# A change to a kernel

A Trainium2 kernel in raw Bass. Each change is traced through the code before it is run; then its result is given, and at the end why.

## The inputs

From the reference program:

~~~python
kernel_name = 'mk_early_fusion_d1_tok_img512_r4_613f12'
~~~

The reference program's inputs, by name, type and shape:

~~~text
x: float32 [16, 1, 128, 128]
txt: float32 [16, 512, 128]
L0_tok_W1_w: float32 [128, 256]
L0_tok_W1_b: float32 [128]
L0_tok_W1_sw: float32 [128, 256]
L0_tok_W1_sb: float32 [128]
L0_tok_W2_w: float32 [128, 256]
L0_tok_W2_b: float32 [128]
L0_tok_W2_sw: float32 [128, 256]
L0_tok_W2_sb: float32 [128]
L0_tok_W3_w: float32 [128, 128]
L0_tok_W3_b: float32 [128]
L0_tok_eps_in1: float32 [256]
L0_tok_eps_out1: float32 [128]
L0_tok_eps_in2: float32 [256]
L0_tok_eps_out2: float32 [128]
L0_attn_qkv_w: float32 [384, 128]
L0_attn_qkv_b: float32 [384]
L0_attn_out_w: float32 [128, 128]
L0_attn_out_b: float32 [128]
L0_attn_decay_w: float32 [8, 128]
L0_attn_decay_b: float32 [8]
L0_attn_norm_scale: float32 [128]
L0_ffn_Wa: float32 [3, 160, 160]
L0_ffn_ba: float32 [3, 160]
L0_ffn_Ws: float32 [3, 160, 160]
L0_ffn_bs: float32 [3, 160]
~~~

## The kernel

This version passes the check below. Parts that the changes do not touch are left out, as marked.

~~~python
from contextlib import ExitStack
import numpy as np
import concourse.bass as bass
from concourse import mybir
F32 = mybir.dt.float32
BF16 = mybir.dt.bfloat16
ALU = mybir.AluOpType
ACT = mybir.ActivationFunctionType
P = 128
BATCHES = 16
PAIRS = BATCHES // 2
D = 128
H = 8
E = D // H
C = 64
TEXT = 512
CHUNKS = (C + TEXT) // C
TILES = 3
GROUPS = CHUNKS // TILES
GT = TILES * P
VD = D + H
W1E = E + 1
SV = H * W1E
H_RING = 2 * GROUPS
PIX = 256
LN_EPS = 1e-5
RMS_EPS = 1e-8
DEN_EPS = 1e-6 * E ** 0.5
CST = {"U": (0, P), "ones": (P, P), "ident": (2 * P, P), "mask": (3 * P, C), "blocks": (3 * P + C, SV),
       "pos": (3 * P + C + SV, P)}
CST_N = 3 * P + C + SV + P
WTS = {"wq": (0, D), "wk": (D, D), "wvd": (2 * D, VD), "wo": (2 * D + VD, D), "w3": (3 * D + VD, D)}
WTS_N = 4 * D + VD
COL = {n: i for i, n in enumerate(["bq", "bk", "b1", "sb1", "eo1", "b2", "sb2", "eo2",
                                   "ei1a", "ei1b", "ei2a", "ei2b"])}
ROW = {"vd": (0, VD), "o": (VD, D), "w3": (VD + D, D), "ns": (VD + 2 * D, D), "eo1": (VD + 3 * D, D),
       "eo2": (VD + 4 * D, D)}
ROW_N = VD + 5 * D
def build(nc, txt, patches, cst_in, wts_in, noisy_w, noisy_sw, cols_in, rows_in, out):
    with ExitStack() as ctx:
        def sb(name, shape, dt=F32):
            return ctx.enter_context(nc.sbuf_tensor(name, shape, dt))
        def ps(name, shape):
            return ctx.enter_context(nc.psum_tensor(name, shape, F32))
        def sem(name):
            return ctx.enter_context(nc.semaphore(name))
        cst = sb("cst", [P, CST_N])
        wts = sb("wts", [P, WTS_N])
        w12 = sb("w12", [P, 4, D])
        sw12 = sb("sw12", [P, 4, D])
        nz12 = sb("nz12", [P, 4, D])
        cols = sb("cols", [P, len(COL)])
        rows = sb("rows", [P, ROW_N])
        pix = sb("pix", [P, 2, BATCHES * C])
        cst_of = {n: cst[:, a:a + w] for n, (a, w) in CST.items()}
        w_of = {n: wts[:, a:a + w] for n, (a, w) in WTS.items()}
        row_of = {n: rows[:, a:a + w] for n, (a, w) in ROW.items()}
        col = {n: cols[:, i:i + 1] for n, i in COL.items()}
        roots = sb("roots", [P, 6 + 2 * D])
        rootn = sb("rootn", [P, 6 + 2 * D])
        noise = sb("noise", [P, 6 + 2 * D])
        epsv = sb("epsv", [P, 6 + 2 * D])
        bias12 = sb("bias12", [P, 2])
        minus_half = sb("minus_half", [P, TILES])
        ones_b = sb("ones_b", [P, P], BF16)
        BR = VD + 2 * D
        part = [sb(f"part{i}", [P, BR], BF16) for i in range(3)]
# ... lines 68 to 80 stand in the diff
        stat = ring("stat", [P, TILES, 6])
        mv = ring("mv", [P, TILES, 2])
        ve = ring("ve", [P, 2, TILES])
        rn = ring("rn", [P, 2, TILES])
        xn = ring("xn", [P, TILES, D])
        xT = ring("xT", [P, GT])
        eq = ring("eq", [P, GT])
        rq = ring("rq", [P, GT])
        ek = ring("ek", [P, GT])
        rk = ring("rk", [P, GT])
        q = ring("q", [P, GT])
        k = ring("k", [P, GT])
        qbd = ring("qbd", [P, H, GT])
        ez = ring("ez", [P, TILES, H])
        eu = ring("eu", [P, TILES, H])
        er = ring("er", [P, TILES, H])
        lam = ring("lam", [P, TILES, H])
        L = ring("L", [P, TILES, H])
        before = ring("before", [P, TILES, H])
        cc = ring("cc", [P, TILES, H])
        vp = ring("vp", [P, TILES, H, W1E])
        ktok = ring("ktok", [P, TILES, D])
        A = ring("A", [P, H, C])
        S = ring("S", [P, 2, SV])
        den = ring("den", [P, H])
        rden = ring("rden", [P, H])
# ... lines 107 to 111 left out
        ms = ring("ms", [P, TILES])
        rr = ring("rr", [P, TILES])
        tt = ring("tt", [P, TILES, D])
        h2 = ring("h2", [P, TILES, D])
        stat2 = ring("stat2", [P, TILES, 6])
        mv2 = ring("mv2", [P, TILES, 2])
        ve2 = ring("ve2", [P, 2, TILES])
# ... lines 119 to 121 left out
        bankX = ps("bankX", [P, 512])
        bankT = ps("bankT", [P, 512])
        bankV = ps("bankV", [P, 512])
        bankS = [ps("bankS0", [P, 512]), ps("bankS1", [P, 512])]
        state = ps("state", [P, 2, 512])
        bankO = ps("bankO", [P, 512])
        xT_ps = bankX[:, 0:GT]
        k_ps = bankX[:, 0:GT]
        q_ps = bankX[:, 0:GT]
        kt_ps = bankX[:, 0:GT]
        v_ps = bankV[:, 0:TILES * VD].rearrange("p (t n) -> p t n", t=TILES)
        cum_ps = bankV[:, TILES * VD:TILES * VD + TILES * H]
# ... lines 134 to 139 stand in the diff
        s_set = sem("set_dve")
# ... lines 141 to 150 stand in the diff
            sem(n) for n in ("xT_product", "xT_copied", "q_product", "k_product", "q_exp", "k_exp", "q_ready",
                             "k_ready"))
        s_qbd = [sem(f"q_blocks{g}") for g in range(GROUPS)]
        s_vps, s_ez, s_lam, s_L, s_before, s_cum, s_clip, s_dk, s_vp, s_ktps, s_kt = (
            sem(n) for n in ("v_product", "decay_exp", "lam_steps", "log_decay", "before_steps", "cum_product",
                             "clipped", "dk_ready", "vp_ready", "ktok_product", "ktok_copied"))
        s_sc, s_A, s_nd, s_on, s_st, s_S, s_oTps, s_oT, s_ops, s_osq = (
            sem(n) for n in ("scores_ready", "A_masked", "sums_ready", "norm_steps", "state_added", "state_copied",
                             "oT_product", "oT_copied", "o_product", "o_read"))
        s_ms, s_rr, s_t, s_h2, s_st2, s_rn2, s_y = (
            sem(n) for n in ("mean_square", "rms_inverse", "scaled", "h2_ready", "stat2_steps", "rn2_steps",
                             "y_ready"))
        s_out = [sem(f"stored{g}") for g in range(GROUPS)]
        text = txt.rearrange("b (c l) d -> b l c d", l=C)
        final = out.rearrange("b (c l) d -> b l c d", l=C)
        block = ctx.enter_context(nc.Block())
        def at(p, g):
            return p + g // GROUPS, g % GROUPS, GROUPS * p + g
        def over_steps(eng, step):
            step(0, 0, -2, True, False, False, False)
# ... lines 171 to 187 stand in the diff
        def wait_apart(eng, *waits):
            waits = [(s, v if isinstance(v, int) else eng.to_reg(v)) for s, v in waits]
            eng.wait_ge(cst_in_sem, 16)
            for s, v in waits:
                wait(eng, s, v)
        @block.sync
        def _(sp):
            sp.dma_start(rows[:], rows_in[0:1, :].broadcast_to([P, ROW_N])).then_inc(rows_sem, 16)
            sp.dma_start(cols[:], cols_in).then_inc(rows_sem, 16)
            sp.dma_start(w12[:], noisy_w).then_inc(n_sem, 16)
            sp.dma_start(sw12[:], noisy_sw).then_inc(n_sem, 16)
            sp.dma_start(pix[:], patches).then_inc(pix_sem, 16)
            sp.dma_start(wts[:], wts_in).then_inc(wts_sem, 16)
            sp.dma_start(cst[:], cst_in).then_inc(cst_in_sem, 16)
            def load(p, odd, g):
                pp, r, _ = at(p, g)
                slot = h_slot(odd, g)
                c0 = TILES * r
                j0 = 1 if r == 0 else 0
                for half in (0, 1):
                    sp.dma_start(h[slot][half * C:half * C + C, j0:TILES, :],
                                 text[2 * pp + half][:, c0 + j0 - 1:c0 + TILES - 1, :]).then_inc(s_hload[slot], 16)
            for g in range(GROUPS):
                load(0, 0, g)
            def step(p, odd, g, ahead, new, cur, old):
                if new:
                    pn, rn_, n = at(p, g + 1)
                    wait_apart(sp, (s_q, n + 1), (s_sc, TILES * (n - 2)))
                    if isinstance(n, int) and n < GROUPS:
                        sp.wait_ge(s_zero, 1)
                    for hd in range(H):
                        sp.dma_start(qbd[rn_][E * hd:E * hd + E, hd, :],
                                     q[rn_][E * hd:E * hd + E, :]).then_inc(s_qbd[rn_], 16)
                if cur and (ahead and not (isinstance(p, int) and p == PAIRS - 1)):
                    wait_apart(sp, (s_h2, at(p, g - 3)[2] + 1))
                    load(p, odd, g + 3)
                if old:
                    pm, r, m = at(p, g - 1)
                    wait_apart(sp, (s_y, m + 1))
                    for half in (0, 1):
                        sp.dma_start(final[2 * pm + half][:, TILES * r:TILES * r + TILES, :],
                                     y[r][half * C:half * C + C]).then_inc(s_out[r], 16)
            over_steps(sp, step)
            for r in range(GROUPS):
# ... lines 232 to 256 stand in the diff
                pc, r, c = at(p, g)
                _, mr, m = at(p, g - 1)
                def scores(pair, c, r, j):
                    t = TILES * r + j
                    T = TILES * c + j
                    if j == 0:
                        pe.wait_ge(s_k, c + 1)
                        pe.wait_ge(s_qbd[r], 16 * H * (pair + 1))
                    wait(pe, s_A, T if t == 0 else T - 1)
                    for half in (0, 1):
                        x0 = P * j + C * half
                        mm = pe.matmul(bankS[t % 2][C * half:C * half + C, :], k[r][:, x0:x0 + C],
                                       qbd[r][:, :, x0:x0 + C], start=True, stop=True)
                    mm.then_inc(s_sc, 1)
                def turn(c, r, j):
                    T = TILES * c + j
                    pe.wait_ge(s_on, 3 * T + 3)
                    wait(pe, s_osq, T)
                    pe.transpose(oT_ps, on[j][:, :], cst_of["ident"]).then_inc(s_oTps, 1)
                def attend(c, r, j):
                    T = TILES * c + j
                    first = r == 0 and j == 0
                    if not first:
                        wait(pe, s_S, T)
                    wait_apart(pe, (s_A, T + 1), (s_on, 3 * T))
                    for half in (0, 1):
                        x0 = P * j + C * half
                        dst = nd_ps[C * half:C * half + C]
                        if not first:
                            pe.matmul(dst, q[r][:, x0:x0 + C], S[j][:, half, :], start=True, stop=False,
                                      skip_group_check=True)
                    for hd in range(H):
                        for half in (0, 1):
                            rows_ = slice(C * half, C * half + C)
                            mm = pe.matmul(nd_ps[rows_, W1E * hd:W1E * hd + W1E], A[j][rows_, hd, :],
                                           vp[r][rows_, j, hd, :], start=(first and hd == 0), stop=(hd == H - 1),
                                           skip_group_check=True)
                    mm.then_inc(s_nd, 1)
                def project(c, r, j):
                    T = TILES * c + j
                    pe.wait_ge(s_oT, T + 1)
                    pe.matmul(o_ps, ones_b[:, :], bias_o[:, 0, :], start=True, stop=False)
                    pe.matmul(o_ps, oT[j][:, :], w_of["wo"], start=False, stop=True).then_inc(s_ops, 1)
                def add_state(c, r, j):
                    T = TILES * c + j
                    if j == 0:
                        pe.wait_ge(s_kt, c + 1)
                        pe.wait_ge(s_vp, c + 1)
                    wait(pe, s_S, T)
                    for half in (0, 1):
                        rows_ = slice(C * half, C * half + C)
                        mm = pe.matmul(state[:, half, 0:SV], ktok[r][rows_, j, :], vp[r][rows_, j, :, :],
                                       start=(r == 0 and j == 0), stop=True, skip_group_check=True)
                    mm.then_inc(s_st, 1)
                if new:
                    pe.wait_ge(s_ln, 3 * n + 3)
                    wait(pe, s_kt, n)
                    for j in range(TILES):
                        mm = pe.transpose(xT_ps[:, P * j:P * j + P], xn[nr][:, j, :], cst_of["ident"])
                    mm.then_inc(s_xTps, 1)
# ... lines 317 to 331 stand in the diff
                    turn(c, r, 0)
                if new:
                    wait(pe, s_vp, n)
                    pe.matmul(bankV[:, 0:TILES * VD], ones_b[:, :], bias_vd[:, :, :], start=True, stop=False,
                              skip_group_check=True)
                    for j in range(TILES):
                        mm = pe.matmul(v_ps[:, j, :], xT[nr][:, P * j:P * j + P], w_of["wvd"], start=False,
                                       stop=(j == TILES - 1), skip_group_check=True)
                    mm.then_inc(s_vps, 1)
# ... lines 341 to 353 stand in the diff
                    pe.matmul(cum_ps, cst_of["ones"], before[nr][:, :, :], start=False, stop=True).then_inc(s_cum, 1)
                if cur:
                    project(c, r, 1)
                if new:
                    pe.wait_ge(s_k, n + 1)
                    for j in range(TILES):
                        mm = pe.transpose(kt_ps[:, P * j:P * j + P], k[nr][:, P * j:P * j + P], cst_of["ident"])
                    mm.then_inc(s_ktps, 1)
                    scores(pn, n, nr, 0)
            over_steps(pe, step)
        @block.scalar
        def _(act):
            act.wait_ge(s_root, 1)
# ... lines 367 to 375 stand in the diff
                _, mr, m = at(p, g - 1)
                def copy_turned(c, j):
                    act.wait_ge(s_oTps, TILES * c + j + 1)
                    act.activation(oT[j][:, :], oT_ps, ACT.Copy).then_inc(s_oT, 1)
                def read_o(c, r, j):
                    act.wait_ge(s_ops, TILES * c + j + 1)
                    act.activation(o[r][:, j, :], o_ps, ACT.Copy)
                    act.activation(sq[j][:, :], o_ps, ACT.Square, accum_out=ss[r][:, j:j + 1]).then_inc(s_osq, 1)
# ... lines 384 to 410 stand in the diff
                    act.activation(vp[nr][:, :, :, E], cc[nr][:, :, :], ACT.Exp, scale=-1.0).then_inc(s_dk, 1)
                if cur:
                    read_o(c, r, 1)
                if new:
                    act.wait_ge(s_ktps, n + 1)
                    act.activation(ktok[nr][:, :, :], kt_ps.rearrange("p (t n) -> p t n", t=TILES),
                                   ACT.Copy).then_inc(s_kt, 1)
            over_steps(act, step)
        @block.vector
        def _(dve):
            dve.wait_ge(rows_sem, 32)
            steps = [0]
            def link(ins):
                steps[0] += 1
                ins.then_inc(s_set, 1)
                dve.wait_ge(s_set, steps[0])
            dve.tensor_copy(epsv[:, 0:1], col["eo1"])
            dve.tensor_copy(epsv[:, 1:2], col["eo2"])
            dve.tensor_copy(epsv[:, 2:6], cols[:, COL["ei1a"]:COL["ei1a"] + 4])
# ... lines 430 to 435 stand in the diff
            link(dve.tensor_copy(part[1][:, :], rest[0][:, :]))
            link(dve.tensor_tensor(rest[1][:, :], rest[0][:, :], part[1][:, :], ALU.subtract))
            link(dve.tensor_copy(part[2][:, :], rest[1][:, :]))
            dve.memset(ones_b[:, :], 1.0)
            dve.memset(bias_vd[:, :, :], 0.0)
            link(dve.memset(bias_o[:, :, :], 0.0))
            for i in range(3):
                rw = slice(32 * i, 32 * i + 1)
                for j in range(TILES):
# ... lines 445 to 487 stand in the diff
                pc, r, c = at(p, g)
                _, mr, m = at(p, g - 1)
                def mask(c, r, j):
                    t = TILES * r + j
                    dve.wait_ge(s_sc, TILES * c + j + 1)
                    dve.tensor_tensor(A[j][:, :, :], bankS[t % 2][:, :].rearrange("p (h l) -> p h l", h=H),
                                      cst_of["mask"][:, None, :].broadcast_to([P, H, C]), ALU.mult).then_inc(s_A, 1)
                def norm(c, r, j):
                    T = TILES * c + j
                    nd = nd_ps.rearrange("p (h e) -> p h e", h=H)
                    dve.wait_ge(s_nd, T + 1)
                    dve.scalar_tensor_tensor(den[j][:, :], vp[r][:, j, :, E], DEN_EPS, nd[:, :, E], ALU.mult,
                                             ALU.add).then_inc(s_on, 1)
                    dve.wait_ge(s_on, 3 * T + 1)
                    dve.reciprocal(rden[j][:, :], den[j][:, :]).then_inc(s_on, 1)
                    dve.wait_ge(s_on, 3 * T + 2)
                    dve.tensor_tensor(on[j][:, :].rearrange("p (h e) -> p h e", h=H), nd[:, :, 0:E],
                                      rden[j][:, :, None].broadcast_to([P, H, E]), ALU.mult).then_inc(s_on, 1)
                def copy_state(c, r, j):
                    dve.wait_ge(s_st, TILES * c + j + 1)
                    dve.tensor_tensor(S[(j + 1) % TILES][:, :, :], state[:, :, 0:SV],
                                      cst_of["blocks"][:, None, :].broadcast_to([P, 2, SV]), ALU.mult).then_inc(s_S, 1)
                def statistics(stat, mv, ve, s, n, src, eps):
                    for j in range(TILES):
                        ins = dve.bn_stats(stat[:, j, :], src[:, j, :])
                    ins.then_inc(s, 1)
                    wait_apart(dve, (s, 3 * n + 1))
                    for j in range(TILES):
                        ins = dve.bn_aggr(mv[:, j, :], stat[:, j, :])
                    ins.then_inc(s, 1)
                    dve.wait_ge(s, 3 * n + 2)
                    dve.tensor_scalar(ve[:, 0, :], mv[:, :, 1], eps, None, ALU.add)
                    dve.tensor_scalar(ve[:, 1, :], mv[:, :, 0], -1.0, None, ALU.mult).then_inc(s, 1)
# ... lines 521 to 538 stand in the diff
                        ins = dve.scalar_tensor_tensor(tt[mr][:, j, :], o[mr][:, j, :], rr[mr][:, j:j + 1],
                                                       row_of["ns"], ALU.mult, ALU.mult)
                    ins.then_inc(s_t, 1)
                if new:
                    dve.wait_ge(s_ez, n + 1)
                    dve.tensor_scalar(eu[nr][:, :, :], ez[nr][:, :, :], 1.0, None, ALU.add).then_inc(s_lam, 1)
                    dve.wait_ge(s_lam, 3 * n + 1)
                    dve.reciprocal(er[nr][:, :, :], eu[nr][:, :, :]).then_inc(s_lam, 1)
                    dve.wait_ge(s_lam, 3 * n + 2)
                    dve.tensor_scalar(lam[nr][:, :, :], er[nr][:, :, :], 0.1, 0.9, ALU.mult, ALU.add).then_inc(s_lam, 1)
                if cur:
# ... lines 550 to 558 stand in the diff
                    else:
                        dve.tensor_tensor(before[nr][:, 0, :], before[nr - 1][:, TILES - 1, :], L[nr - 1][:, TILES - 1, :],
                                          ALU.add).then_inc(s_before, 1)
                    for j in range(1, TILES):
# ... lines 563 to 590 stand in the diff
            for r in range(GROUPS):
                ins = pool.memset(qbd[r][:, :, :], 0.0)
# ... lines 593 to 612 stand in the diff
                    pool.wait_ge(s_ln, 3 * a + 1)
                    pool.tensor_tensor(rn[ar][:, 1, :], ve[ar][:, 1, :], rn[ar][:, 0, :], ALU.mult).then_inc(s_ln, 1)
                    wait_apart(pool, (s_ln, 3 * a + 2))
                    for j in range(TILES):
# ... lines 617 to 622 stand in the diff
                    pool.wait_ge(s_rn2, 3 * m + 1)
                    pool.tensor_tensor(rn2[mr][:, 1, :], ve2[mr][:, 1, :], rn2[mr][:, 0, :], ALU.mult).then_inc(s_rn2, 1)
                    pool.tensor_scalar(sc2[mr][:, :], rn2[mr][:, 0, :], 1.0, None, ALU.add).then_inc(s_rn2, 1)
                if old:
                    wait_apart(pool, (s_rn2, 3 * m + 3), (s_out[mr], 32 * pm))
                    for j in range(TILES):
                        ins = pool.tensor_scalar(y[mr][:, j, :], h2[mr][:, j, :], sc2[mr][:, j:j + 1],
                                                 rn2[mr][:, 1, j:j + 1], ALU.mult, ALU.add)
                    ins.then_inc(s_y, 1)
            over_steps(pool, step)
    return nc
def _constants():
# ... lines 635 to 640 left out
    blocks = ((s[:, None] // E) == (np.arange(SV)[None, :] // W1E)).astype(np.float32)
    div = np.exp(np.arange(0, D, 2, dtype=np.float32) * np.float32(-np.log(10000.0) / D)).astype(np.float32)
    ang = np.arange(C, dtype=np.float32)[:, None] * div
    pos = np.stack([np.sin(ang), np.cos(ang)], axis=-1).reshape(C, D).astype(np.float32)
    return np.concatenate([U, ones, ident, mask, blocks, np.concatenate([pos, pos])], axis=1)
def kernel(**inputs):
# ... lines 647 to 658 left out
    cols = np.stack([qkv_b[0:D], qkv_b[D:2 * D], w("tok_W1_b"), w("tok_W1_sb"), w("tok_eps_out1"), w("tok_W2_b"),
# ... lines 660 to 663 left out
    arrays = {"txt": a["txt"], "patches": x, "constants": _constants(), "weights": wts, "noisy_w": noisy_w,
              "noisy_sw": noisy_sw, "columns": cols, "rows": rows}
# ... lines 666 to 675 left out
~~~

## The check

Each version is built for the chip and then run in the instruction-level simulator with its race detector on. The run must end, and the outputs must be finite and agree with the reference within bounds. A version can fail by a data race, a semaphore race, a deadlock, NaN or inf, wrong values, a read of memory that it has not written, or a refusal by the build. The simulator fills memory that was never written with NaN and refuses most reads of bytes that still belong to an earlier tile.

## Change 1, to the kernel above

~~~diff
--- before.py
+++ after.py
@@ -68,13 +68,17 @@
         rest = [sb(f"rest{i}", [P, BR]) for i in range(2)]
         bias_vd = sb("bias_vd", [P, TILES, VD], BF16)
         bias_o = sb("bias_o", [P, 2, D], BF16)
-        ge = sb("ge", [P, 512])
-        gl = sb("gl", [P, 512])
-        gn = sb("gn", [P, 512])
-        gr = sb("gr", [P, 512])
-        gm = sb("gm", [P, 512])
-        u = sb("u", [P, 2, 512])
-        himg = sb("himg", [P, PAIRS, D])
+        IMG = 2 * P
+        gate = sb("gate", [P, IMG])
+        inner = sb("inner", [P, IMG])
+        clamped = sb("clamped", [P, IMG])
+        expg = sb("expg", [P, IMG])
+        num = sb("num", [P, IMG])
+        below = sb("below", [P, IMG])
+        inv = sb("inv", [P, IMG])
+        ratio = sb("ratio", [P, IMG])
+        gated = sb("gated", [P, IMG])
+        u = sb("u", [P, IMG])
         def ring(name, shape, dt=F32):
             return [sb(f"{name}{g}", shape, dt) for g in range(GROUPS)]
         h = [sb(f"h{i}", [P, TILES, D]) for i in range(H_RING)]
@@ -134,6 +138,9 @@
         nd_ps = bankO[:, 0:SV]
         oT_ps = bankT[:, 0:D]
         o_ps = bankT[:, D:2 * D]
+        gate_ps = bankT[:, 0:IMG]
+        inner_ps = bankT[:, IMG:2 * IMG]
+        himg_ps = bankT[:, 0:IMG]
         cst_in_sem, wts_sem, n_sem, rows_sem, pix_sem = (
             sem(n) for n in ("cst_loaded", "wts_loaded", "noisy_loaded", "rows_loaded", "pix_loaded"))
         s_zero = sem("zeroed")
@@ -141,10 +148,9 @@
         s_root = sem("rooted")
         s_noise = sem("noisy_ready")
         s_bias = sem("bias_parts")
-        s_gps, s_ge, s_u, s_hps, s_himg, s_gd = (
-            sem(n) for n in ("gate_product", "gate_exp", "u_ready", "himg_product", "himg_ready", "gate_dve"))
+        s_gps, s_ge, s_hps, s_himg, s_gd = (
+            sem(n) for n in ("gate_product", "gate_exp", "himg_product", "himg_ready", "gate_steps"))
         s_hload = [sem(f"h_loaded{i}") for i in range(H_RING)]
-        s_himgc = sem("himg_copied")
         s_stat = sem("stat_steps")
         s_ln = sem("ln_steps")
         s_xTps, s_xT, s_qps, s_kps, s_qer, s_ker, s_q, s_k = (
@@ -171,17 +177,25 @@
             step(0, 0, -1, True, True, False, False)
             for g in range(GROUPS):
                 step(0, 0, g, True, True, True, g > 0)
-            with eng.Fori(0, (PAIRS - 2) // 2) as turn:
+            with eng.Fori(0, (PAIRS - 4) // 2) as turn:
                 for i in range(2):
                     for g in range(GROUPS):
                         step(2 * turn + (1 + i), 1 - i, g, True, True, True, True)
+            for p in (PAIRS - 3, PAIRS - 2):
+                for g in range(GROUPS):
+                    step(p, p % 2, g, True, True, True, True)
             for g in range(GROUPS):
                 step(PAIRS - 1, 1, g, g + 2 < GROUPS, g + 1 < GROUPS, True, True)
             step(PAIRS - 1, 1, GROUPS, False, False, False, True)
         def odd_at(odd, g):
             return (odd + g // GROUPS) % 2
+        GATE = 9
         def h_slot(odd, g):
             return (GROUPS * odd + g) % H_RING
+        def gate_here(p, g):
+            return g == GROUPS - 1 and not (isinstance(p, int) and p >= PAIRS - 2)
+        def h_here(p):
+            return not (isinstance(p, int) and p in (0, PAIRS - 1))
         def wait(eng, s, value):
             if not isinstance(value, int) or value > 0:
                 eng.wait_ge(s, value)
@@ -232,25 +246,23 @@
                 sp.wait_ge(s_out[r], 32 * PAIRS)
         @block.tensor
         def _(pe):
+            def image_gate(x0, n):
+                for dst, layer in ((gate_ps, 0), (inner_ps, 1)):
+                    for kt in range(2):
+                        mm = pe.matmul(dst[:, 0:n], w12[:, 2 * layer + kt, :], x0(kt), start=(kt == 0), stop=(kt == 1))
+                mm.then_inc(s_gps, 1)
+            def image_h(turn, n):
+                pe.wait_ge(s_gd, GATE * turn + GATE)
+                for x0 in range(0, n, P):
+                    pe.matmul(himg_ps[:, x0:x0 + P], ones_b[:, :], bias_o[:, 1, :], start=True, stop=False)
+                    mm = pe.matmul(himg_ps[:, x0:x0 + P], u[:, x0:x0 + P], w_of["w3"], start=False, stop=True)
+                mm.then_inc(s_hps, 1)
             pe.wait_ge(s_noise, 1)
             pe.wait_ge(pix_sem, 16)
-            for n in range(2):
-                if n:
-                    pe.wait_ge(s_u, 1)
-                for layer, bank in ((0, bankX), (1, bankT)):
-                    for kt in range(2):
-                        mm = pe.matmul(bank[:, :], w12[:, 2 * layer + kt, :], pix[:, kt, 512 * n:512 * n + 512],
-                                       start=(kt == 0), stop=(kt == 1))
-                mm.then_inc(s_gps, 1)
+            image_gate(lambda kt: pix[:, kt, 0:IMG], IMG)
             pe.wait_ge(s_bias, 1)
             pe.wait_ge(wts_sem, 16)
-            for pr in range(PAIRS):
-                if pr % 4 == 0:
-                    pe.wait_ge(s_u, pr // 4 + 1)
-                dst = bankS[pr // 4][:, P * (pr % 4):P * (pr % 4) + P]
-                pe.matmul(dst, ones_b[:, :], bias_o[:, 1, :], start=True, stop=False)
-                mm = pe.matmul(dst, u[:, pr // 4, P * (pr % 4):P * (pr % 4) + P], w_of["w3"], start=False, stop=True)
-            mm.then_inc(s_hps, 1)
+            image_h(0, IMG)
             pe.wait_ge(cst_in_sem, 16)
             def step(p, odd, g, ahead, new, cur, old):
                 pn, nr, n = at(p, g + 1)
@@ -317,15 +329,18 @@
                 if cur:
                     scores(pc, c, r, 1)
                     add_state(c, r, 0)
-                if old:
-                    turn(m, mr, TILES - 1)
-                if cur:
-                    attend(c, r, 0)
-                if old:
-                    project(m, mr, TILES - 1)
                 if new:
                     pe.wait_ge(s_xT, n + 1)
                     pe.matmul(q_ps, w_of["wq"], xT[nr][:, :], start=True, stop=True).then_inc(s_qps, 1)
+                if old:
+                    turn(m, mr, TILES - 1)
+                if cur:
+                    attend(c, r, 0)
+                if old:
+                    project(m, mr, TILES - 1)
+                if new:
+                    pe.wait_ge(s_qer, n + 1)
+                    pe.matmul(k_ps, w_of["wk"], xT[nr][:, :], start=True, stop=True).then_inc(s_kps, 1)
                 if cur:
                     scores(pc, c, r, 2)
                     add_state(c, r, 1)
@@ -341,13 +356,23 @@
                 if cur:
                     attend(c, r, 1)
                     project(c, r, 0)
-                if new:
-                    pe.wait_ge(s_qer, n + 1)
-                    pe.matmul(k_ps, w_of["wk"], xT[nr][:, :], start=True, stop=True).then_inc(s_kps, 1)
                 if cur:
                     add_state(c, r, 2)
-                    turn(c, r, 1)
+                    if gate_here(p, g):
+                        pe.wait_ge(s_osq, TILES * c + 1)
+                        image_gate(lambda kt: pix[:, kt, bass.ds(P * (p + 2), P)], P)
+                    elif g == 0 and h_here(p):
+                        pe.wait_ge(s_osq, TILES * c + 1)
+                        image_h(p, P)
+                    else:
+                        turn(c, r, 1)
                     attend(c, r, 2)
+                    if gate_here(p, g):
+                        pe.wait_ge(s_gd, GATE * (p + 1) + 2)
+                        turn(c, r, 1)
+                    elif g == 0 and h_here(p):
+                        pe.wait_ge(s_himg, p + 1)
+                        turn(c, r, 1)
                 if new:
                     pe.wait_ge(s_before, 3 * n + 3)
                     pe.matmul(cum_ps, cst_of["U"], L[nr][:, :, :], start=True, stop=False)
@@ -367,9 +392,10 @@
             act.activation(roots[:, :], roots[:, :], ACT.Sqrt)
             act.activation(rootn[:, :], rootn[:, :], ACT.Sqrt).then_inc(s_root, 1)
             act.preload_act_table_set("natural_log_exp_and_others")
-            for n in range(2):
-                act.wait_ge(s_gd, 7 * n + 2)
-                act.activation(ge[:, :], ge[:, :], ACT.Exp).then_inc(s_ge, 1)
+            def image_exp(turn, n):
+                act.wait_ge(s_gd, GATE * turn + 3)
+                act.activation(expg[:, 0:n], clamped[:, 0:n], ACT.Exp).then_inc(s_ge, 1)
+            image_exp(0, IMG)
             def step(p, odd, g, ahead, new, cur, old):
                 pn, nr, n = at(p, g + 1)
                 pc, r, c = at(p, g)
@@ -384,27 +410,29 @@
                 if new:
                     act.wait_ge(s_xTps, n + 1)
                     act.activation(xT[nr][:, :], xT_ps, ACT.Copy).then_inc(s_xT, 1)
-                if old:
-                    copy_turned(m, TILES - 1)
-                    read_o(m, mr, TILES - 1)
-                if new:
                     act.wait_ge(s_qps, n + 1)
                     act.activation(eq[nr][:, :], q_ps, ACT.Exp, bias=col["bq"])
                     act.activation(rq[nr][:, :], q_ps, ACT.Relu, bias=col["bq"]).then_inc(s_qer, 1)
-                if cur:
-                    copy_turned(c, 0)
-                if new:
-                    act.wait_ge(s_vps, n + 1)
-                    act.activation(ez[nr][:, :, :], v_ps[:, :, D:VD], ACT.Exp, scale=-1.0).then_inc(s_ez, 1)
-                if cur:
-                    read_o(c, r, 0)
+                if old:
+                    copy_turned(m, TILES - 1)
+                    read_o(m, mr, TILES - 1)
                 if new:
                     act.wait_ge(s_kps, n + 1)
                     act.activation(ek[nr][:, :], k_ps, ACT.Exp, bias=col["bk"])
                     act.activation(rk[nr][:, :], k_ps, ACT.Relu, bias=col["bk"]).then_inc(s_ker, 1)
+                if cur:
+                    copy_turned(c, 0)
+                if new:
+                    act.wait_ge(s_vps, n + 1)
+                    act.activation(ez[nr][:, :, :], v_ps[:, :, D:VD], ACT.Exp, scale=-1.0).then_inc(s_ez, 1)
+                if cur:
+                    read_o(c, r, 0)
+                if new:
                     act.wait_ge(s_lam, 3 * n + 3)
                     act.activation(L[nr][:, :, :], lam[nr][:, :, :], ACT.Ln).then_inc(s_L, 1)
                 if cur:
+                    if gate_here(p, g):
+                        image_exp(p + 1, P)
                     copy_turned(c, 1)
                 if new:
                     act.wait_ge(s_clip, n + 1)
@@ -430,6 +458,19 @@
             link(dve.tensor_copy(epsv[:, 6:], rows[:, ROW["eo1"][0]:ROW["eo1"][0] + 2 * D]))
             dve.tensor_scalar(roots[:, :], epsv[:, :], 0.0, None, ALU.max)
             dve.tensor_scalar(rootn[:, :], epsv[:, :], -1.0, 0.0, ALU.mult, ALU.max).then_inc(s_root, 1)
+            dve.wait_ge(s_root, 2)
+            link(dve.tensor_tensor(noise[:, :], roots[:, :], rootn[:, :], ALU.subtract))
+            dve.wait_ge(n_sem, 32)
+            for layer in range(2):
+                eo = noise[:, 6 + D * layer:6 + D * layer + D]
+                for kt in range(2):
+                    i = 2 * layer + kt
+                    dve.scalar_tensor_tensor(nz12[:, i, :], eo, noise[:, 2 + i:3 + i], sw12[:, i, :], ALU.mult, ALU.mult)
+                bias_cols = cols[:, COL["b1"] + 3 * layer:COL["b1"] + 3 * layer + 2]
+                ins = dve.scalar_tensor_tensor(bias12[:, layer:layer + 1], noise[:, layer:layer + 1], bias_cols[:, 1:2],
+                                               bias_cols[:, 0:1], ALU.mult, ALU.add)
+            link(ins)
+            dve.tensor_tensor(w12[:, :, :], w12[:, :, :], nz12[:, :, :], ALU.add).then_inc(s_noise, 1)
             full = rows[:, 0:BR]
             link(dve.tensor_copy(part[0][:, :], full))
             link(dve.tensor_tensor(rest[0][:, :], full, part[0][:, :], ALU.subtract))
@@ -445,43 +486,31 @@
                     dve.tensor_copy(bias_vd[rw, j, :], part[i][rw, 0:VD])
                 ins = dve.tensor_copy(bias_o[rw, :, :], part[i][rw, VD:BR].rearrange("p (t n) -> p t n", t=2))
             ins.then_inc(s_bias, 1)
-            dve.wait_ge(s_root, 2)
-            link(dve.tensor_tensor(noise[:, :], roots[:, :], rootn[:, :], ALU.subtract))
-            dve.wait_ge(n_sem, 32)
-            for layer in range(2):
-                eo = noise[:, 6 + D * layer:6 + D * layer + D]
-                for kt in range(2):
-                    i = 2 * layer + kt
-                    dve.scalar_tensor_tensor(nz12[:, i, :], eo, noise[:, 2 + i:3 + i], sw12[:, i, :], ALU.mult, ALU.mult)
-                bias_cols = cols[:, COL["b1"] + 3 * layer:COL["b1"] + 3 * layer + 2]
-                ins = dve.scalar_tensor_tensor(bias12[:, layer:layer + 1], noise[:, layer:layer + 1], bias_cols[:, 1:2],
-                                               bias_cols[:, 0:1], ALU.mult, ALU.add)
-            link(ins)
-            dve.tensor_tensor(w12[:, :, :], w12[:, :, :], nz12[:, :, :], ALU.add).then_inc(s_noise, 1)
-            for n in range(2):
-                a = 7 * n
-                dve.wait_ge(s_gps, n + 1)
-                dve.tensor_scalar(gl[:, :], bankX[:, :], bias12[:, 0:1], None, ALU.add).then_inc(s_gd, 1)
-                dve.wait_ge(s_gd, a + 1)
-                dve.tensor_scalar(ge[:, :], gl[:, :], 20.0, None, ALU.min).then_inc(s_gd, 1)
-                dve.wait_ge(s_ge, n + 1)
-                dve.scalar_tensor_tensor(gn[:, :], ge[:, :], 2.0, ge[:, :], ALU.add, ALU.mult).then_inc(s_gd, 1)
-                dve.wait_ge(s_gd, a + 3)
-                dve.tensor_scalar(gr[:, :], gn[:, :], 2.0, None, ALU.add).then_inc(s_gd, 1)
+            def image_reads(turn, n):
+                dve.wait_ge(s_gps, turn + 1)
+                dve.tensor_scalar(gate[:, 0:n], gate_ps[:, 0:n], bias12[:, 0:1], None, ALU.add).then_inc(s_gd, 1)
+                dve.tensor_scalar(inner[:, 0:n], inner_ps[:, 0:n], bias12[:, 1:2], None, ALU.add).then_inc(s_gd, 1)
+                dve.wait_ge(s_gd, GATE * turn + 1)
+                dve.tensor_scalar(clamped[:, 0:n], gate[:, 0:n], 20.0, None, ALU.min).then_inc(s_gd, 1)
+            def image_u(turn, n):
+                a = GATE * turn
+                dve.wait_ge(s_ge, turn + 1)
+                dve.scalar_tensor_tensor(num[:, 0:n], expg[:, 0:n], 2.0, expg[:, 0:n], ALU.add, ALU.mult).then_inc(s_gd, 1)
                 dve.wait_ge(s_gd, a + 4)
-                dve.reciprocal(gm[:, :], gr[:, :]).then_inc(s_gd, 1)
+                dve.tensor_scalar(below[:, 0:n], num[:, 0:n], 2.0, None, ALU.add).then_inc(s_gd, 1)
                 dve.wait_ge(s_gd, a + 5)
-                dve.tensor_tensor(gn[:, :], gn[:, :], gm[:, :], ALU.mult).then_inc(s_gd, 1)
+                dve.reciprocal(inv[:, 0:n], below[:, 0:n]).then_inc(s_gd, 1)
+                dve.tensor_tensor(gated[:, 0:n], gate[:, 0:n], inner[:, 0:n], ALU.mult).then_inc(s_gd, 1)
                 dve.wait_ge(s_gd, a + 6)
-                dve.tensor_tensor(gl[:, :], gl[:, :], gn[:, :], ALU.mult).then_inc(s_gd, 1)
-                dve.wait_ge(s_gd, a + 7)
-                dve.scalar_tensor_tensor(u[:, n, :], bankT[:, :], bias12[:, 1:2], gl[:, :], ALU.add,
-                                         ALU.mult).then_inc(s_u, 1)
+                dve.tensor_tensor(ratio[:, 0:n], num[:, 0:n], inv[:, 0:n], ALU.mult).then_inc(s_gd, 1)
+                dve.wait_ge(s_gd, a + 8)
+                dve.tensor_tensor(u[:, 0:n], gated[:, 0:n], ratio[:, 0:n], ALU.mult).then_inc(s_gd, 1)
+            image_reads(0, IMG)
+            image_u(0, IMG)
             dve.wait_ge(cst_in_sem, 16)
             dve.wait_ge(s_hps, 1)
-            for pr in range(PAIRS):
-                ins = dve.tensor_tensor(himg[:, pr, :], bankS[pr // 4][:, P * (pr % 4):P * (pr % 4) + P],
-                                        cst_of["pos"], ALU.add)
+            for pr in range(2):
+                ins = dve.tensor_tensor(h[h_slot(pr, 0)][:, 0, :], himg_ps[:, P * pr:P * pr + P], cst_of["pos"], ALU.add)
             ins.then_inc(s_himg, 1)
             def step(p, odd, g, ahead, new, cur, old):
                 pn, nr, n = at(p, g + 1)
@@ -521,18 +550,26 @@
                 if cur:
                     mask(c, r, 1)
                     copy_state(c, r, 0)
-                    norm(c, r, 0)
                 if new:
                     dve.wait_ge(s_qer, n + 1)
                     dve.scalar_tensor_tensor(q[nr][:, :], eq[nr][:, :], 1.0, rq[nr][:, :], ALU.min,
                                              ALU.add).then_inc(s_q, 1)
-                if cur:
+                if ahead:
+                    pa, ar, a = at(p, g + 2)
+                    ah = h_slot(odd, g + 2)
+                    dve.wait_ge(s_hload[ah], 16 * (pa - odd_at(odd, g + 2)) + 32)
+                    statistics(stat[ar], mv[ar], ve[ar], s_stat, a, h[ah], LN_EPS)
+                if cur:
+                    norm(c, r, 0)
                     mask(c, r, 2)
+                    copy_state(c, r, 1)
+                if new:
+                    dve.wait_ge(s_ker, n + 1)
+                    dve.scalar_tensor_tensor(k[nr][:, :], ek[nr][:, :], 1.0, rk[nr][:, :], ALU.min,
+                                             ALU.add).then_inc(s_k, 1)
                 if old:
                     dve.wait_ge(s_osq, TILES * (m + 1))
                     dve.tensor_scalar(ms[mr][:, :], ss[mr][:, :], 1.0 / D, RMS_EPS, ALU.mult, ALU.add).then_inc(s_ms, 1)
-                if cur:
-                    copy_state(c, r, 1)
                 if old:
                     dve.wait_ge(s_rr, m + 1)
                     for j in range(TILES):
@@ -550,9 +587,6 @@
                     norm(c, r, 1)
                     copy_state(c, r, 2)
                 if new:
-                    dve.wait_ge(s_ker, n + 1)
-                    dve.scalar_tensor_tensor(k[nr][:, :], ek[nr][:, :], 1.0, rk[nr][:, :], ALU.min,
-                                             ALU.add).then_inc(s_k, 1)
                     dve.wait_ge(s_L, n + 1)
                     if nr == 0:
                         dve.memset(before[nr][:, 0, :], 0.0).then_inc(s_before, 1)
@@ -563,28 +597,28 @@
                         dve.wait_ge(s_before, 3 * n + j)
                         dve.tensor_tensor(before[nr][:, j, :], before[nr][:, j - 1, :], L[nr][:, j - 1, :],
                                           ALU.add).then_inc(s_before, 1)
-                if ahead:
-                    pa, ar, a = at(p, g + 2)
-                    ah = h_slot(odd, g + 2)
-                    dve.wait_ge(s_hload[ah], 16 * (pa - odd_at(odd, g + 2)) + 32)
-                    if ar == 0:
-                        dve.wait_ge(s_himgc, pa + 1)
-                    statistics(stat[ar], mv[ar], ve[ar], s_stat, a, h[ah], LN_EPS)
-                if old:
-                    dve.wait_ge(s_h2, m + 1)
-                    statistics(stat2[mr], mv2[mr], ve2[mr], s_st2, m, h2[mr], LN_EPS)
-                if cur:
+                if cur:
+                    if gate_here(p, g):
+                        image_reads(p + 1, P)
+                    elif g == 0 and h_here(p):
+                        dve.wait_ge(s_h2, at(p, GROUPS - H_RING)[2] + 1)
+                        dve.wait_ge(s_hps, p + 1)
+                        dve.tensor_tensor(h[h_slot(odd, GROUPS)][:, 0, :], himg_ps[:, 0:P], cst_of["pos"],
+                                          ALU.add).then_inc(s_himg, 1)
                     norm(c, r, 2)
                 if new:
                     dve.wait_ge(s_cum, n + 1)
                     dve.tensor_scalar(cc[nr][:, :, :], cum_ps.rearrange("p (t h) -> p t h", t=TILES), -50.0, 50.0,
                                       ALU.max, ALU.min).then_inc(s_clip, 1)
                     dve.wait_ge(s_dk, n + 1)
-                    for j in range(TILES):
-                        ins = dve.tensor_tensor(vp[nr][:, j, :, 0:E], v_ps[:, j, 0:D].rearrange("p (h e) -> p h e", h=H),
-                                                vp[nr][:, j, :, E:W1E].broadcast_to([P, H, E]), ALU.mult)
-                    ins.then_inc(s_vp, 1)
+                    dve.tensor_tensor(vp[nr][:, :, :, 0:E], v_ps[:, :, 0:D].rearrange("p t (h e) -> p t h e", h=H),
+                                      vp[nr][:, :, :, E:W1E].broadcast_to([P, TILES, H, E]), ALU.mult).then_inc(s_vp, 1)
                     mask(n, nr, 0)
+                if old:
+                    dve.wait_ge(s_h2, m + 1)
+                    statistics(stat2[mr], mv2[mr], ve2[mr], s_st2, m, h2[mr], LN_EPS)
+                if cur and gate_here(p, g):
+                    image_u(p + 1, P)
             over_steps(dve, step)
         @block.gpsimd
         def _(pool):
@@ -593,20 +627,11 @@
             ins.then_inc(s_zero, 1)
             pool.memset(minus_half[:, :], -0.5).then_inc(s_zero, 1)
             pool.wait_ge(s_zero, 2)
-            pool.wait_ge(s_himg, 1)
             def step(p, odd, g, ahead, new, cur, old):
                 pa, ar, a = at(p, g + 2)
                 ah = h_slot(odd, g + 2)
                 pm, mr, m = at(p, g - 1)
                 mh = h_slot(odd, g - 1)
-                if ahead and ar == 0:
-                    wait(pool, s_h2, a - H_RING + 1)
-                    pool.tensor_copy(h[ah][:, 0:1, :], himg[:, bass.ds(pa, 1), :]).then_inc(s_himgc, 1)
-                if old:
-                    pool.wait_ge(s_ms, m + 1)
-                    pool.tensor_tensor(rr[mr][:, :], ms[mr][:, :], minus_half[:, :], ALU.pow).then_inc(s_rr, 1)
-                    pool.wait_ge(s_t, m + 1)
-                    pool.tensor_tensor(h2[mr][:, :, :], h[mh][:, :, :], tt[mr][:, :, :], ALU.add).then_inc(s_h2, 1)
                 if ahead:
                     pool.wait_ge(s_stat, 3 * a + 3)
                     pool.tensor_tensor(rn[ar][:, 0, :], ve[ar][:, 0, :], minus_half[:, :], ALU.pow).then_inc(s_ln, 1)
@@ -617,6 +642,11 @@
                         ins = pool.tensor_scalar(xn[ar][:, j, :], h[ah][:, j, :], rn[ar][:, 0, j:j + 1],
                                                  rn[ar][:, 1, j:j + 1], ALU.mult, ALU.add)
                     ins.then_inc(s_ln, 1)
+                if old:
+                    pool.wait_ge(s_ms, m + 1)
+                    pool.tensor_tensor(rr[mr][:, :], ms[mr][:, :], minus_half[:, :], ALU.pow).then_inc(s_rr, 1)
+                    pool.wait_ge(s_t, m + 1)
+                    pool.tensor_tensor(h2[mr][:, :, :], h[mh][:, :, :], tt[mr][:, :, :], ALU.add).then_inc(s_h2, 1)
                 if old:
                     pool.wait_ge(s_st2, 3 * m + 3)
                     pool.tensor_tensor(rn2[mr][:, 0, :], ve2[mr][:, 0, :], minus_half[:, :], ALU.pow).then_inc(s_rn2, 1)
~~~

### Trace

1. The hunks in order.
- Buffers: `ge`..`himg` become `gate`, `inner`, `clamped`, `expg`, `num`, `below`, `inv`, `ratio`, `gated`, `u`, each 256 columns wide.
- PSUM: `gate_ps`, `inner_ps` and `himg_ps` are views of `bankT`, beside `oT_ps` and `o_ps`.
- Semaphores: `s_u` and `s_himgc` go; `s_gd` now takes 9 per turn.
- `over_steps`: the Fori is shorter and p=5,6 are unrolled. `GATE`, `gate_here`, `h_here` are added.
- PE: the prologue handles two pairs; later pairs are done inside the steps; `q_ps` and `k_ps` products move earlier.
- ACT: the q, k and turned reads are reordered, and `image_exp` is added.
- DVE: noise comes before bias parts. `image_reads` and `image_u` are new. Image rows go straight into `h`. Statistics, k and stat2 move. The vp multiply becomes one instruction.
- Pool: the `himg` copy and `wait_ge(s_himg, 1)` go, and the ahead work precedes the old work.

2. Trip counts. CHUNKS=9, GROUPS=3, H_RING=6, PAIRS=8. `Fori(0, 2)` gives p=1..4, then 5, 6, then 7. Parity: p=1 has odd 1, p=2 odd 0, p=5 odd 1, p=6 odd 0. Every pair is covered once.

3. Image turns. `gate_here` holds at g=2 for p=0..5, giving turns 1..6 on `P * (p + 2)`, pairs 2..7. The last slice is 896..1023 of 1024 columns, so it is in bounds. `h_here` holds at g=0 for p=1..6, and `image_h(p, P)` consumes turn p, which is pair p+1. Six producers meet six consumers. `s_gps`, `s_ge`, `s_hps` and `s_himg` each reach p+1 at turn p.

4. `s_gd` counts per turn: gate 1, inner 2, clamped 3, num 4, below 5, inv 6, gated 7, ratio 8, u 9. ACT waits +3 for `clamped`; `below` waits +4, `inv` +5, `ratio` +6, `u` +8. `gated` reads `gate` and `inner`, both covered by the earlier wait for +4. PE waits +9 for `u`. Every same-engine read in this chain has a wait for its writer.

5. Could `bankT` collide? Before `image_gate` or `image_h`, PE waits `s_osq >= 3c+1`, so ACT has finished `o_ps` of j=0, and `oT_ps` of j=0 was copied before that. After a gate, `turn(c, r, 1)` waits `s_gd >= 9(p+1)+2`, both DVE reads done. After `image_h` it waits `s_himg >= p+1`. Between them only `attend(c, r, 2)` runs, in `bankO`. The start flag clears only has_written bits over the bank, as the PSUM page of the Trainium skill states; each 128-column group closes before the next opens, so no sum is lost.

6. Does a cycle of waits arise at g=2? DVE runs `norm(1)`, `copy_state(2)`, the before chain, `image_reads`, `norm(2)`. PE runs `add_state(2)`, the gate, `attend(2)`, then waits for DVE's +2. `image_reads` needs only the gate. ACT does L before `image_exp`, so the before chain is fed. At g=0 DVE waits `s_h2 >= 3p-2` and `s_hps`; pool finished chunk 3p-3 in an earlier step, and `u` was made at the end of step (p-1, 2). No cycle.

7. The reordered bank X work: q overwrites xT after `s_xT`, k overwrites q after `s_qer`, ktok follows `s_k`, and the next xT waits `s_kt`. In DVE order, q, statistics, `norm(0)`, `mask(2)`, `copy_state(1)`, k, each waits for PE or ACT work issued before anything that depends on it. Pool's ahead work needs `s_stat`, which DVE issues before it waits on `s_rr`. This closes.

8. The merged vp multiply reads `v_ps` with strides 136, 16, 1 and counts 3, 8, 16: three free dims on each operand. The DVE scalar-operands page of the Trainium skill gives the tensor-tensor layout three 3-D patterns, and partitions are counted apart. Only `v_ps` is in PSUM, so the one-PSUM-input rule is kept.

9. New `h` row writes at p=1..6, g=0. The slot is `(3*odd + 3) % 6`; its old chunk is 3p-3, and `s_h2 >= 3p-2` covers pool's last read. SP loads rows 1..2 of that slot, so the bytes are apart. The next reader is DVE `bn_stats` at g=1. Is the DVE write complete by then? PE waits `s_himg >= p+1`, then issues the cum product, and DVE waits `s_cum >= n+1` in the same step. The chain through PE orders the write before the read.

10. The same question at the prologue. The writer is `dve.tensor_tensor(h[h_slot(pr, 0)][:, 0, :], himg_ps[...], cst_of["pos"], ALU.add)` for pr=0 (slot 0) and pr=1 (slot 3), then `ins.then_inc(s_himg, 1)`. The next executed code is `step(0, 0, -2, True, False, False, False)`. `cur`, `new` and `old` are false, so `mask`, `copy_state` and the q part are skipped. With `ahead`, a=0 and ah=0: `dve.wait_ge(s_hload[ah], 32)`, then `bn_stats(stat[:, 0, :], src[:, 0, :])` reads `h[0][:, 0, :]`.

11. Does the `s_hload[0]` wait cover it? It counts the two SP loads of rows 1 and 2, issued with no dependence on DVE. The last DVE wait before the write is `s_hps >= 1`, which precedes the write. No DVE wait for `s_himg` exists; the only ones left are on PE at p>=1. Before the change, pool waited `s_himg` and DVE waited `s_himgc` for this row; both went with the copy.

12. Does queue order suffice? The VectorE page of the Trainium skill says the drain between DVE operations does not make a same-engine read-after-write safe, and calls for a semaphore. It also reports that one intervening DVE op removed the stale read in measurement, and here the pr=1 write to slot 3 does intervene. That is a measurement about timing; it is not a semaphore order. Elsewhere this kernel has waits on DVE's own results, such as `link`, `s_on`, `s_lam`, `s_stat`, `s_gd`. A detector that needs such waits finds this pair unordered.

13. Slot 3 is first read at p=0, g=1, after DVE has waited on many of its own later instructions, such as `s_stat`. Pool's first read of `h[0]` waits `s_stat >= 3`, incremented by later DVE work. Those close; only the first `bn_stats` remains exposed.

14. Weighing: counts, bank sharing and wait order hold, and values would be right in program order. The remaining fault is the first statistics read of the image row in `h[0]`, written by the same engine with no wait on `s_himg`. It is met on every schedule, before any main step. The forecast is a data race; the doubt is whether the detector accepts the pair because another DVE operation stands between.

Verdict before the run: it fails with a data race (chance of passing: 32 in 100).

### Result

The version failed with a data race.

~~~text
RaceCondition: Single-core race (core 0)
READ(h0) without proper synchronization with prior op WRITE(h0) which is DVE instruction #44, but this READ is only synchronized with DVE instructions through #43.
Prior Instruction I-3871 : DVE TensorTensor wait:S[himg_product]>=1 out=[dt.float32@h0_set:[[384, 128], [1, 128]]] in=[dt.float32@bankT_set:[[512, 128], [1, 128]], dt.float32@cst_set+584:[[712, 128], [1, 128]]] op=AluOpType.add 
Current Instruction I-3874 : DVE BNStats wait:S[h_loaded0]>=32 out=[dt.float32@stat0_set:[[18, 128], [1, 6]]] in=[dt.float32@h0_set:[[384, 128], [1, 128]]] 
~~~

## Trying a fix

Steps 10 and 11 found this fault: WRITE #44 is the pr=0 image row and I-3874 the first `bn_stats`, carrying only `h_loaded0`>=32. The repair supplies a DVE wait for `s_himg`; after the loop, one wait covers both rows.

~~~diff
--- before.py
+++ after.py
@@ -513,4 +513,5 @@
                 ins = dve.tensor_tensor(h[h_slot(pr, 0)][:, 0, :], himg_ps[:, P * pr:P * pr + P], cst_of["pos"], ALU.add)
             ins.then_inc(s_himg, 1)
+            dve.wait_ge(s_himg, 1)
             def step(p, odd, g, ahead, new, cur, old):
                 pn, nr, n = at(p, g + 1)
~~~

The increment sits on the pr=1 add, behind the pr=0 add on DVE, so the wait orders both writes before `bn_stats`. It adds no cycle: the add needs only `s_hps` and the loaded constants. Later `s_himg` increments follow the wait. Later image rows have the chain through PE and `s_cum` from step 9. The doubt is a second fault inside the rearranged steps that the early stop hid. A pass is likelier than not. Chance of passing: 82 in 100.

The patched version passed the check.

The run confirms that the race on h0 is gone and that no second fault was hidden behind it in the check; the patched version was not run on a chip. The patch cures the fault: the wait orders both prologue writes before the first `bn_stats`. That read now also waits for the write to slot 3, which it does not need.

## Why change 1 failed

The rule that decides the case is that, with no explicit drain between, a read of a buffer needs a wait that covers its own engine's write. It comes from the message and from the VectorE page that step 12 names. Before the change, pool's `pool.wait_ge(s_himg, 1)` and DVE's `dve.wait_ge(s_himgc, pa + 1)` protected this row. That page also measured one intervening DVE op removing the stale read, and the write to slot 3 intervenes, so harm on a chip is unclear and not run.

The trace in hindsight. The forecast was right, and by the true cause. Steps 10 and 11 decided it. Step 12 weighed the intervening write to slot 3 correctly, and the result settles the doubt left in step 14: the detector does not accept that as order. Recounted and holding: `s_gd` 9 per turn, image turns 1..6, `s_himg` p+1 at turn p, slot 3 first read at p=0, g=1. One clause of step 7 is false: the statistics in that DVE order wait for SP's loads through `s_hload` and for DVE's own `s_stat`, not for PE or ACT work. SP issued that load in an earlier step, or before the steps for chunks 0 to 2, so the conclusion of step 7 stands. The later image rows of step 9 have no DVE wait on `s_himg` and are ordered through PE and `s_cum`. Step 9's order through PE and `s_cum` agrees with the code. The failing run stopped before it, and the patched version passed with no further wait there.

To carry over. When a producer of a buffer moves from one engine onto the engine that reads it, and the copy between them is dropped with its semaphores, check that every read, in the prologue too, is still ordered after that engine's own write by a wait, directly or through another engine, or by an explicit drain; a wait for the loads of neighbouring rows does not cover it.
